# A change to a kernel

A Trainium2 kernel in raw Bass. Each change is traced through the code before it is run; then its result is given, and at the end why.

## The inputs

From the reference program:

~~~python
kernel_name = 'mk_conv_preact_d2_conv_nchw512_13c884'
~~~

The reference program's inputs, by name, type and shape:

~~~text
x: float32 [8, 512, 32, 32]
L0_conv_cv1_w: float32 [512, 512, 1, 1]
L0_conv_cv1_bn: float32 [4, 512]
L0_conv_cv2_w: float32 [512, 1024, 1, 1]
L0_conv_cv2_bn: float32 [4, 512]
L0_conv_m_cv1_w: float32 [2, 256, 256, 3, 3]
L0_conv_m_cv1_bn: float32 [2, 4, 256]
L0_conv_m_qkv_w: float32 [2, 768, 256, 1, 1]
L0_conv_m_rw: float32 [2, 1, 4, 64, 1, 32]
L0_conv_m_rh: float32 [2, 1, 4, 64, 32, 1]
L0_conv_m_cv2_w: float32 [2, 256, 256, 1, 1]
L0_conv_m_cv2_bn: float32 [2, 4, 256]
L1_conv_conv_w: float32 [512, 32, 3, 3]
L1_conv_bn1_gamma: float32 [512]
L1_conv_bn1_beta: float32 [512]
L1_conv_bn2_gamma: float32 [512]
L1_conv_bn2_beta: float32 [512]
L1_conv_prelu_a: float32 [512]
~~~

## The kernel

This version passes the check below. Parts that the changes do not touch are left out, as marked.

~~~python
from contextlib import ExitStack
import concourse.bass as bass
from concourse import mybir
P = 128
F32 = mybir.dt.float32
F32R = mybir.dt.float32r
F16 = mybir.dt.float16
BF16 = mybir.dt.bfloat16
ACT = mybir.ActivationFunctionType
ALU = mybir.AluOpType
AX = mybir.AxisListType
HW, W = 1024, 32
NB = 512
NC = HW // NB
ROWS = NB // W
PW = W + 2
HEADS, HD = 4, 64
SCALE = float(HD) ** -0.5
BN0_EPS, GN_EPS, BN1_EPS = 1e-3, 1e-5, 1e-5
TAPS = 9
KT = 2
W3N, WQN, WMN = KT * TAPS * 256, KT * 768, KT * 256
# ... lines 23 to 28 stand in the diff
    with nc.Block() as block:
        for k, engine in enumerate((block.sync, block.gpsimd, block.scalar, block.vector, block.tensor)):
            @engine
            def _(eng, k=k):
                for s in sems[k::5]:
                    eng.sem_inc(s, 1)
def alone(eng, sem):
    eng.sem_inc(sem, 1)
# ... lines 37 to 43 left out
def split_weights(sems, dram, stage, w_hi, w_lo, cols):
    d_stage, s_hi, s_lo = sems
    n_piece = (cols + PIECE - 1) // PIECE
    span = lambda i: slice(i * PIECE, min(cols, (i + 1) * PIECE))
# ... lines 48 to 65 left out
def program(nc, x, w_cv1, w_b, w_cv2, bn0, rw, rh, w1_rows, w1_t, bn1, out):
    B = x.shape[0]
# ... lines 68 to 73 left out
    with ExitStack() as top:
        def keep(name, shape, dt):
            return top.enter_context(nc.sbuf_tensor(name, shape, dt))
        bank = top.enter_context(nc.psum_tensor("bank", [P, 8, NB], F32))
# ... lines 78 to 86 left out
def phase_a(nc, B, CT, x_v, w_cv1, bn0, y_d, bank, bn_s, bn_o, group_avg, mhalf):
    with ExitStack() as ctx:
        def sb(name, shape, dt):
            return ctx.enter_context(nc.sbuf_tensor("a_" + name, shape, dt))
        def sem(name):
            sems.append(ctx.enter_context(nc.semaphore("a_" + name)))
            return sems[-1]
# ... lines 94 to 102 left out
        stats = sb("stats", [P, CT, NC, 6], F32)
# ... lines 104 to 123 left out
        G8 = CT * NC
        SLOTS = 4
# ... lines 126 to 130 left out
        def _(sp):
# ... lines 132 to 137 left out
            def image(j, u, left):
# ... lines 139 to 144 left out
                for g in range(G8):
                    sp.wait_ge(s_y, 1 + SLOTS + G8 * n + g + 1)
                    alone(sp, s_spare)
                    sp.dma_start(y_d[n, g // NC][:, (g % NC) * NB:(g % NC + 1) * NB],
                                 y_sb[:, g % SLOTS, :]).then_inc(d_y[g % SLOTS], 16)
            images(sp, B, image)
            for i in range(SLOTS):
                sp.wait_ge(d_y[i], 1 + 16 * B * G8 // SLOTS)
        @block.gpsimd
        def _(pool):
# ... lines 155 to 173 left out
        def _(dve):
# ... lines 175 to 187 left out
            def statistics(n, pairs, u):
                dve.wait_ge(d_x[u], 1 + 16 * CT * pairs)
                c = base + LINKS * n
                for t in range(CT):
                    for k in range(NC):
# ... lines 193 to 221 left out
        def _(act):
# ... lines 223 to 226 left out
            def group(n, j, u, g):
                m = g // NC
                act.wait_ge(s_mm, 1 + G8 * n + g + 1)
# ... lines 230 to 232 left out
            act.sem_inc(s_y, SLOTS)
# ... lines 234 to 236 left out
            def image(j, u, left):
                n = 2 * j + u
                for g in range(G8):
                    group(n, j, u, g)
                    if g == 2 and left:
                        act.wait_ge(s_mm, 1 + G8 * n)
# ... lines 243 to 245 left out
        def _(pe):
# ... lines 247 to 252 left out
            def group(n, u, g):
                m, c = g // NC, g % NC
                if g == 0:
                    pe.wait_ge(s_xl, 1 + CT * (n + 1))
                pe.wait_ge(s_y, 1 + G8 * n + g + 1)
                px = slice(c * NB, (c + 1) * NB)
                ps = bank[:, g % SLOTS, :]
                for k in range(CT):
                    wk = slice(k * 512 + m * P, k * 512 + (m + 1) * P)
                    pe.matmul(ps, w_hi[:, wk], xh[:, u, k, px], start=k == 0, stop=False)
                    pe.matmul(ps, w_hi[:, wk], xl[:, u, k, px], start=False, stop=False)
                    mm = pe.matmul(ps, w_lo[:, wk], xh[:, u, k, px], start=False, stop=k == CT - 1)
                mm.then_inc(s_mm, 1)
# ... lines 266 to 270 left out
            def image(j, u, left):
                n = 2 * j + u
                for g in range(G8):
# ... lines 274 to 279 left out
def phase_b(nc, B, w_b, rw, rh, y_d, rs_d, bank, bn_s, bn_o):
    L = w_b.shape[0]
    with ExitStack() as ctx:
        def sb(name, shape, dt):
            return ctx.enter_context(nc.sbuf_tensor("b_" + name, shape, dt))
        def sem(name):
            sems.append(ctx.enter_context(nc.semaphore("b_" + name)))
            return sems[-1]
# ... lines 288 to 295 left out
        y_in = sb("y_in", [P, KT, HW], F32)
        yp_h = sb("yp_h", [P, KT, PW, PW], F32R)
        yp_l = sb("yp_l", [P, KT, PW, PW], F32R)
        z_h = sb("z_h", [P, KT, HW], F32R)
        z_l = sb("z_l", [P, KT, HW], F32R)
# ... lines 301 to 306 left out
        v_h = sb("v_h", [P, 8, 2, 3, HD], F32R)
        v_l = sb("v_l", [P, 8, 2, 3, HD], F32R)
        a_f = sb("a_f", [P, 2, HW], F32)
        a_h = sb("a_h", [P, 2, HW], F32R)
        a_l = sb("a_l", [P, 2, HW], F32R)
# ... lines 312 to 316 left out
        o_h = sb("o_h", [P, KT, HW], F32R)
        o_l = sb("o_l", [P, KT, HW], F32R)
# ... lines 319 to 324 left out
        d_y = sem2("d_y")
        s_yhi, s_ylo = sem("s_yhi"), sem("s_ylo")
        s_cv, s_raw, s_zf, s_zhi, s_zlo = sem("s_cv"), sem("s_raw"), sem("s_zf"), sem("s_zhi"), sem("s_zlo")
        s_qk, s_v = sem("s_qk"), sem("s_v")
        s_qhi, s_qlo = sem("s_qhi"), sem("s_qlo")
        s_kr, s_kf, s_khi, s_klo = sem("s_kr"), sem("s_kf"), sem("s_khi"), sem("s_klo")
# ... lines 331 to 337 stand in the diff
        d_res, s_res, d_out = sem2("d_res"), sem("s_res"), sem2("d_out")
        n_piece = (WBN + PIECE - 1) // PIECE
        w3 = lambda w: w[:, 0:W3N].rearrange("p (k t c) -> p k t c", k=KT, t=TAPS)
        wq = lambda w: w[:, W3N:W3N + WQN].rearrange("p (k c) -> p k c", k=KT)
        wm = lambda w: w[:, W3N + WQN:WBN].rearrange("p (k c) -> p k c", k=KT)
        w3h, w3l, wqh, wql, wmh, wml = w3(w_hi), w3(w_lo), wq(w_hi), wq(w_lo), wm(w_hi), wm(w_lo)
        W_SLOT = [(n_piece + 1) // 2, n_piece // 2]
        def span(i):
            return slice(i * PIECE, min(WBN, (i + 1) * PIECE))
        def own(h):
            return slice(HD * (h % 2), HD * (h % 2) + HD)
        def other(h):
            return own(h + 1)
        def first_other(h):
            return slice(HD * (1 - h % 2), HD * (1 - h % 2) + 1)
        def px(c):
            return slice(c * NB, (c + 1) * NB)
        def two(b0):
            return bank[:, b0:b0 + 2, :].rearrange("p a n -> p (a n)")
# ... lines 357 to 367 left out
        def _(pe):
            CONV_BANK = [2, 3, 4, 5]
            def conv_terms(g):
                c, m = g // 2, g % 2
                co = slice(m * P, (m + 1) * P)
                terms = []
                for k in range(KT):
                    for t in range(TAPS):
                        dy, dx = t // 3, t % 3
                        win = (slice(None), k, slice(dy + ROWS * c, dy + ROWS * (c + 1)), slice(dx, dx + W))
                        terms += [(w3h[:, k, t, co], yp_h[win]), (w3h[:, k, t, co], yp_l[win]),
                                  (w3l[:, k, t, co], yp_h[win])]
                return terms
            def conv(i, g, lo, hi):
                terms = conv_terms(g)
                ps = bank[:, CONV_BANK[g], :].rearrange("p (r c) -> p r c", c=W)
                if lo == 0:
                    pe.wait_ge(s_yhi, 1 + KT * (i + 1))
                    pe.wait_ge(s_ylo, 1 + KT * (i + 1))
                for n in range(lo, min(hi, len(terms))):
                    mm = pe.matmul(ps, terms[n][0], terms[n][1], start=n == 0, stop=n == len(terms) - 1)
                if lo < len(terms) <= hi:
                    mm.then_inc(s_cv, 1)
            def start(l):
                pe.wait_ge(s_const, 2)
                pe.wait_ge(s_const_rows, 3)
                pe.wait_ge(s_whi, 1 + n_piece * (l + 1))
                pe.wait_ge(s_wlo, 1 + n_piece * (l + 1))
                pe.wait_ge(s_cf, 1 + 4 * B * l)
# ... lines 397 to 428 stand in the diff
                        mm = pe.matmul(ps, z_l[:, k, j], wqh[:, k, 512:768], start=False, stop=k == KT - 1)
                mm.then_inc(s_v, 1)
            def max_block(it, h, n, b0):
                for c in range(NC):
                    mm = pe.matmul(bank[:, b0 + c, :], qq[:, h % 2, n:HW:8], kk[:, h % 2, px(c)], start=True, stop=True)
# ... lines 434 to 472 stand in the diff
                pe.wait_ge(d_qq[0], 1 + 16 * (2 * it + p + 1))
                pe.wait_ge(s_khi, 1 + 4 * it + ha + 1)
                pe.wait_ge(s_klo, 1 + 4 * it + ha + 1)
# ... lines 476 to 526 stand in the diff
                pe.wait_ge(s_af, 1 + 32 * (it + 1))
                pe.wait_ge(s_ah, 1 + 32 * (it + 1))
                for g in range(4):
                    c, co = g // 2, slice((g % 2) * P, (g % 2 + 1) * P)
                    for k in range(KT):
                        pe.matmul(bank[:, g, :], wmh[:, k, co], o_h[:, k, px(c)], start=k == 0, stop=False)
                        pe.matmul(bank[:, g, :], wmh[:, k, co], o_l[:, k, px(c)], start=False, stop=False)
# ... lines 534 to 548 stand in the diff
        @block.scalar
        def _(act):
            def z_raw(i, g):
                act.wait_ge(s_cv, 1 + 4 * i + g + 1)
                act.wait_ge(s_zlo, 1 + 4 * i)
                act.activation(zf[:, g, :], bank[:, 2 + g, :], ACT.Copy).then_inc(s_raw, 1)
            def z_silu(i, g):
                m = g % 2
                if g < 2:
                    act.wait_ge(s_raw, 1 + 2 * i + g + 1)
                    src = zf[:, g, :]
                else:
                    act.wait_ge(s_cv, 1 + 4 * i + g + 1)
                    act.wait_ge(s_zlo, 1 + 4 * i + g - 1)
                    src = bank[:, 2 + g, :]
                act.activation(zf[:, m, :], src, ACT.Silu, scale=coef[:, 0, m:m + 1],
# ... lines 565 to 575 left out
            def qk_high(it, p):
                def k_high(h):
                    act.wait_ge(s_kf, 1 + 2 * it + p + 1)
                    act.activation(kk[own(h), h % 2, :], kf[own(h), :], ACT.Copy).then_inc(s_khi, 1)
                def q_high(h):
                    act.wait_ge(s_qk, 1 + 4 * it + 2 * p + 2)
                    act.activation(qq[own(h), h % 2, :], two(0)[own(h)], ACT.Copy).then_inc(s_qhi, 1)
                k_high(2 * p)
                q_high(2 * p)
                q_high(2 * p + 1)
                k_high(2 * p + 1)
            def o_high(it, h):
                act.wait_ge(s_om, 1 + 4 * it + h + 1)
                act.activation(o_h[own(h), h // 2, :], os[own(h), :], ACT.Copy).then_inc(s_ohi, 1)
            def exps(it, h, t):
                T = 32 * it + 8 * h + t
                act.wait_ge(s_lt, 1 + T + 1)
# ... lines 593 to 614 stand in the diff
                for p in range(2):
                    if has_next:
                        z_raw(it + 1, p)
                    exps(it, 2 * p, 0)
                    for h in (2 * p, 2 * p + 1):
                        for t in range(8):
                            if t < 7:
                                exps(it, h, t + 1)
                            elif h % 2 == 0:
# ... lines 624 to 627 left out
                    if p == 0:
                        qk_high(it, 1)
                if has_next:
# ... lines 631 to 636 left out
                for g in range(4):
                    m = g % 2
                    act.wait_ge(s_cm, 1 + 4 * it + g + 1)
                    if g < 2:
                        act.wait_ge(s_al, 1 + 32 * (it + 1))
# ... lines 642 to 647 left out
        def _(dve):
            def z_low(i, g):
                c, m = g // 2, g % 2
                dve.wait_ge(s_zhi, 1 + 4 * i + g + 1)
                dve.tensor_tensor(z_l[:, m, px(c)], zf[:, m, :], f32(z_h[:, m, px(c)]), ALU.subtract).then_inc(s_zlo, 1)
            def y_low(i):
                for k in range(KT):
                    dve.wait_ge(s_yhi, 1 + KT * i + k + 1)
                    dve.tensor_tensor(yp_l[:, k, 1:1 + W, 1:1 + W], y_in[:, k, :].rearrange("p (r c) -> p r c", c=W),
                                      f32(yp_h[:, k, 1:1 + W, 1:1 + W]), ALU.subtract).then_inc(s_ylo, 1)
            def start(l):
                for i in range(n_piece):
                    dve.wait_ge(s_whi, 1 + n_piece * l + i + 1)
                    k = span(i)
                    dve.tensor_tensor(w_lo[:, k], res[:, i % 2, 0:k.stop - k.start], f32(w_hi[:, k]),
                                      ALU.subtract).then_inc(s_wlo, 1)
                dve.wait_ge(s_cf, 1 + 4 * B * l)
                dve.tensor_copy(coef[:, 0, :], bn_s[:, bass.ds(8 + 4 * l, 4)]).then_inc(s_coef, 1)
                dve.tensor_copy(coef[:, 1, :], bn_o[:, bass.ds(8 + 4 * l, 4)]).then_inc(s_coef, 1)
# ... lines 667 to 672 stand in the diff
                    dve.tensor_tensor(qm[own(h), h % 2, :], two(0)[own(h)], f32(qq[own(h), h % 2, :]),
                                      ALU.subtract).then_inc(s_qlo, 1)
                dve.wait_ge(s_qk, 1 + 4 * it + 2 * p + 1)
                dve.wait_ge(s_kr, 1 + 2 * it + p + 1)
                dve.tensor_tensor(kf[:], two(2), kf[:], ALU.add).then_inc(s_kf, 1)
                def k_low(h):
                    dve.wait_ge(s_khi, 1 + 4 * it + h + 1)
                    dve.tensor_tensor(kk[other(h), h % 2, :], kf[own(h), :], f32(kk[own(h), h % 2, :]),
                                      ALU.subtract).then_inc(s_klo, 1)
                k_low(2 * p)
                q_low(2 * p)
                q_low(2 * p + 1)
                k_low(2 * p + 1)
            def reduce_block(it, h, n, b0):
                dve.wait_ge(s_mx, 1 + 32 * it + 8 * h + n + 1)
                dve.tensor_reduce(mt[:, h % 2, n:n + 1], two(b0), AX.X, ALU.max, negate=True).then_inc(s_mr, 1)
            def a_low(it, h, t):
# ... lines 690 to 698 stand in the diff
                dve.wait_ge(d_s8, 1 + 16 * (4 * it + h + 1))
                dve.reciprocal(r8i[:], r8[:]).then_inc(s_rc, 1)
            def o_mult(it, h):
                dve.wait_ge(d_rb, 1 + 16 * (4 * it + h + 1))
                dve.tensor_tensor(os[own(h), :], os[own(h), :], rb[own(h), :], ALU.mult).then_inc(s_om, 1)
            def o_low(it, h):
# ... lines 705 to 707 left out
            for h in range(2):
                dve.memset(f32(qm[other(h), h, :]), 0.0)
                ins = dve.memset(f32(k1[other(h), h, :]), 0.0)
            ins.then_inc(s_const_rows, 1)
            dve.wait_ge(s_const_rows, 2)
            for h in range(2):
# ... lines 714 to 742 stand in the diff
                                o_mult(it, h - 1)
                            if h > 0 and t == 7:
                                o_low(it, h - 1)
                o_recip(it, 3)
                if has_next:
                    z_low(it + 1, 0)
                    z_low(it + 1, 1)
                o_mult(it, 3)
                o_low(it, 3)
# ... lines 752 to 757 stand in the diff
            def copy(dst, src):
                alone(pool, s_spare_pool)
                return pool.tensor_scalar(dst, src, 1.0, None, ALU.mult)
            for t in (yp_h, yp_l):
                pool.memset(f32(t[:]), 0.0)
            pool.memset(f32(v_l[:, :, :, 1, :]), 0.0)
            pool.memset(f32(v_h[:, :, :, 1, :]), 1.0).then_inc(s_const, 1)
            def y_high(i):
                for k in range(KT):
                    pool.wait_ge(d_y[k], 1 + 16 * (i + 1))
                    pool.wait_ge(s_cv, 1 + 4 * i)
                    copy(yp_h[:, k, 1:1 + W, 1:1 + W],
                         y_in[:, k, :].rearrange("p (r c) -> p r c", c=W)).then_inc(s_yhi, 1)
            def z_high(i, g):
                c, m = g // 2, g % 2
                pool.wait_ge(s_zf, 1 + 4 * i + g + 1)
                copy(z_h[:, m, px(c)], zf[:, m, :]).then_inc(s_zhi, 1)
            def k_rel(it, p):
                pool.wait_ge(s_klo, 1 + 4 * it + 2 * p)
                pool.wait_ge(s_om, 1 + 4 * it + p)
                pool.tensor_tensor(kf[:].rearrange("p (r c) -> p r c", c=W),
                                   rhs[:, p, :].unsqueeze(2).to_broadcast([P, W, W]),
                                   rws[:, p, :].unsqueeze(1).to_broadcast([P, W, W]), ALU.add).then_inc(s_kr, 1)
            def start(l):
                pool.wait_ge(s_const, 2)
                pool.wait_ge(d_r, 1 + 32 * (l + 1))
# ... lines 784 to 797 stand in the diff
                    pool.tensor_tensor(res[:, g % 2, :], res[:, g % 2, :], a_f[:, g % 2, 0:NB],
                                       ALU.add).then_inc(s_res, 1)
            layers(pool, start, image)
        @block.sync
        def _(sp):
            def load_y(l, i, b):
                alone(sp, s_spare)
                for k in range(KT):
                    sp.dma_start(y_in[:, k, :], y_d[b, 2 + KT * l + k]).then_inc(d_y[k], 16)
            def start(l):
# ... lines 808 to 814 left out
                sp.wait_ge(s_ylo, 1 + KT * B * l)
# ... lines 816 to 823 left out
                sp.wait_ge(s_ylo, 1 + KT * (B * l + 1))
# ... lines 825 to 827 left out
            def stacks(it, p):
                for h in (2 * p, 2 * p + 1):
                    sp.wait_ge(s_qhi, 1 + 4 * it + h + 1)
                    sp.dma_start(f32(qq[other(h), h % 2, :]), f32(qq[own(h), h % 2, :])).then_inc(d_qq[h % 2], 16)
                for h in (2 * p, 2 * p + 1):
                    sp.wait_ge(s_khi, 1 + 4 * it + h + 1)
                    sp.dma_start(f32(k1[own(h), h % 2, :]), f32(kk[own(h), h % 2, :])).then_inc(d_k1[h % 2], 16)
            def max_row(it, h):
                sp.wait_ge(s_mr, 1 + 32 * it + 8 * h + 8)
                sp.wait_ge(s_qlo, 1 + 4 * it + h + 1)
                sp.dma_start(f32(qm[first_other(h), h % 2, :]).rearrange("o (p c) -> o p c", c=8),
                             f32(mt[:, h % 2, :])).then_inc(d_m[h % 2], 16)
            def sums(it, h):
                sp.wait_ge(s_os, 1 + 4 * it + h + 1)
# ... lines 842 to 847 left out
            def load_res(l, b, g):
                c, m = g // 2, g % 2
                alone(sp, s_spare)
                sp.dma_start(res[:, g % 2, :], y_d[b, 2 + KT * l + m][:, px(c)]).then_inc(d_res[g % 2], 16)
            def image(it, l, b, has_next, has_next2):
# ... lines 853 to 867 left out
                if has_next2:
                    sp.wait_ge(s_ylo, 1 + KT * (it + 2))
# ... lines 870 to 872 left out
                for g in range(4):
# ... lines 874 to 876 left out
                    sp.dma_start(y_d[b, 4 + KT * l + m][:, px(c)], res[:, m, :]).then_inc(d_out[m], 16)
# ... lines 878 to 883 left out
def phase_d(nc, B, CT, x_v, w_cv2, y_d, x1_d, bank, bn_s, bn_o, x1_mv):
    K8 = 8
    G8 = CT * NC
    with ExitStack() as ctx:
        def sb(name, shape, dt):
            return ctx.enter_context(nc.sbuf_tensor("d_" + name, shape, dt))
        def sem(name):
            sems.append(ctx.enter_context(nc.semaphore("d_" + name)))
            return sems[-1]
# ... lines 893 to 903 left out
        stats = sb("stats", [P, CT, NC, 6], F32)
# ... lines 905 to 910 left out
        s_mm, s_sf, s_x1, s_st, s_ag = sem("s_mm"), sem("s_sf"), sem("s_x1"), sem("s_st"), sem("s_ag")
# ... lines 912 to 918 left out
        def _(sp):
# ... lines 920 to 922 left out
            def load_x(n, g):
                alone(sp, s_spare)
                sp.dma_start(xr[:, g % XS, :], x_v[n, g // NC][:, (g % NC) * NB:(g % NC + 1) * NB]).then_inc(d_x[g % XS], 16)
# ... lines 926 to 933 left out
            def image(j, u, left):
                n = 2 * j + u
                for g in range(G8):
# ... lines 937 to 939 left out
                    sp.wait_ge(s_x1, 1 + G8 * n + g + 1)
                    alone(sp, s_spare)
                    sp.dma_start(x1_d[n, g // NC][:, (g % NC) * NB:(g % NC + 1) * NB], xr[:, g % XS, :]).then_inc(d_o[g % XS], 16)
                    if g >= 1 and g - 1 + XS < G8:
                        q = g - 1
                        sp.wait_ge(d_o[q % XS], 1 + 32 * n + 16 * (q // XS + 1))
                        sp.wait_ge(s_st, 1 + G8 * n + q + 1)
                        load_x(n, q + XS)
                    if g >= XS + 1 and left:
                        q = g - 1
                        sp.wait_ge(d_o[q % XS], 1 + 32 * n + 16 * (q // XS + 1))
                        sp.wait_ge(s_st, 1 + G8 * n + q + 1)
                        load_x(n + 1, q - XS)
                if left:
                    q = G8 - 1
                    sp.wait_ge(d_o[q % XS], 1 + 32 * n + 16 * (q // XS + 1))
                    sp.wait_ge(s_st, 1 + G8 * n + q + 1)
                    load_x(n + 1, q - XS)
            images(sp, B, image)
            for i in range(XS):
                sp.wait_ge(d_o[i], 1 + 16 * B * G8 // XS)
        @block.scalar
        def _(act):
# ... lines 963 to 968 stand in the diff
            for k in range(YS, K8):
                high(0, 0, k)
            def image(j, u, left):
                n = 2 * j + u
                for g in range(G8):
                    m = g // NC
                    act.wait_ge(s_mm, 1 + G8 * n + g + 1)
                    act.wait_ge(s_x1, 1 + G8 * n + max(g - 1, 0))
                    act.activation(sf[:, g % 2, :], bank[:, g % 8, :], ACT.Silu, scale=bn_s[:, 4 + m:5 + m],
                                   bias=bn_o[:, 4 + m:5 + m]).then_inc(s_sf, 1)
# ... lines 979 to 982 left out
        def _(dve):
# ... lines 984 to 991 left out
            def image(j, u, left):
                n = 2 * j + u
                for g in range(G8):
                    if left:
                        low(n + 1, 1 - u, g)
                    dve.wait_ge(s_x1, 1 + G8 * n + g + 1)
                    dve.wait_ge(s_mv, 1 + n)
                    dve.bn_stats(stats[:, g // NC, g % NC, :], xr[:, g % XS, :]).then_inc(s_st, 1)
                dve.wait_ge(s_st, 1 + G8 * (n + 1))
# ... lines 1001 to 1004 left out
                dve.wait_ge(s_ag, 1 + n + 1)
                dve.tensor_copy(x1_mv[:, bass.ds(n, 1), :, :].rearrange("p o t s -> p (o t s)"),
                                mv[:].rearrange("p t s -> p (t s)")).then_inc(s_mv, 1)
            images(dve, B, image)
        @block.gpsimd
        def _(pool):
# ... lines 1011 to 1017 stand in the diff
        @block.tensor
        def _(pe):
            pe.wait_ge(s_whi, 1 + n_piece)
            pe.wait_ge(s_wlo, 1 + n_piece)
            def image(j, u, left):
                n = 2 * j + u
# ... lines 1024 to 1030 stand in the diff
                        wk = slice(k * 512 + m * P, k * 512 + (m + 1) * P)
                        pe.matmul(bank[:, g, :], w_hi[:, wk], yh[:, u, k, px], start=k == 0, stop=False)
                        pe.matmul(bank[:, g, :], w_hi[:, wk], yl[:, u, k, px], start=False, stop=False)
                        mm = pe.matmul(bank[:, g, :], w_lo[:, wk], yh[:, u, k, px], start=False, stop=k == K8 - 1)
                    mm.then_inc(s_mm, 1)
            images(pe, B, image)
def phase_l(nc, B, CT, w1_rows, w1_t, bn1, x1_d, out_v, bank, group_avg, mhalf, x1_mv):
    N = B * CT
    CIN = 32
    with ExitStack() as ctx:
        def sb(name, shape, dt):
            return ctx.enter_context(nc.sbuf_tensor("l_" + name, shape, dt))
        def sem(name):
            sems.append(ctx.enter_context(nc.semaphore("l_" + name)))
            return sems[-1]
# ... lines 1046 to 1071 left out
        hst = sb("hst", [P, CT, B * NC, 6], F32)
# ... lines 1073 to 1081 left out
        s_sg, s_mm, s_h, s_hs = sem("s_sg"), sem("s_mm"), sem("s_h"), sem("s_hs")
# ... lines 1083 to 1087 left out
        G8 = CT * NC
        def h_chunk(n, g):
            return h[:, g // NC, bass.ds(n, 1), (g % NC) * NB:(g % NC + 1) * NB].rearrange("p o n -> p (o n)")
# ... lines 1091 to 1095 left out
        def _(sp):
# ... lines 1097 to 1126 left out
        def _(dve):
# ... lines 1128 to 1133 left out
            def rsqrt(dst, src, eps):
                rsq[0] += 1
                dve.tensor_scalar(t1[:, 0:src.free_size()], src, eps, None, ALU.add).then_inc(s_eps, 1)
                dve.wait_ge(s_rs, 1 + rsq[0])
                link(dve.tensor_copy(dst, t2[:, 0:src.free_size()]))
# ... lines 1139 to 1172 left out
            link(dve.tensor_tensor(wr[:], wr[:], wmv[:, :, 0:1].to_broadcast([P, CT, n_w]), ALU.subtract))
            link(dve.tensor_reduce(wab[:], wr[:], AX.X, ALU.add, apply_absolute_value=True))
            link(dve.tensor_scalar(sw[:], wmv[:, :, 1], float(n_w) / (n_w - 1), None, ALU.mult))
            rsqrt(sw[:], sw[:], 0.0)
            link(dve.tensor_tensor(sw[:], sw[:], wab[:], ALU.mult))
            link(dve.tensor_scalar(sw[:], sw[:], 1.0 / n_w, None, ALU.mult))
# ... lines 1179 to 1185 stand in the diff
            dve.wait_ge(s_hs, 1 + G8 * B)
            for t in range(CT):
                ins = dve.bn_aggr(hmv[:, t, :], hst[:, t, :, :])
            link(ins)
            link(dve.tensor_tensor(v1[:], sw[:], sw[:], ALU.mult))
            link(dve.tensor_tensor(v1[:], v1[:], hmv[:, :, 1], ALU.mult))
# ... lines 1192 to 1197 left out
            def image(j, u, left):
                n = 2 * j + u
                for t in range(CT):
                    T = CT * n + t
                    ut, pt = u_[:, t % 2, :], p_[:, t % 2, :]
                    dve.wait_ge(s_u, 1 + T + 1)
                    dve.scalar_tensor_tensor(ut, h[:, t, bass.ds(n, 1), :].rearrange("p o n -> p (o n)"),
                                             a2[:, t:t + 1], ut, ALU.mult, ALU.add).then_inc(s_v, 1)
                    dve.wait_ge(s_v, 1 + T + 1)
                    dve.wait_ge(s_o, 1 + CT * n + max(0, t - 1))
                    dve.tensor_scalar(pt, ut, 0.0, bnp[:, 4, t:t + 1], ALU.min, ALU.mult).then_inc(s_q, 1)
                    dve.wait_ge(s_q, 1 + T + 1)
# ... lines 1210 to 1212 left out
        def _(pool):
# ... lines 1214 to 1225 left out
        def _(act):
            act.wait_ge(d_w, 49)
            act.wait_ge(s_wz, 3)
            for g in range(4):
                rows = slice(32 * g, 32 * g + 32)
                act.activation(wb[rows, :, :, 32 * g:32 * g + 32], wt[rows, :, :, :], ACT.Sign).then_inc(s_wb, 1)
            act.wait_ge(s_aff, 2)
            def signs(j, u):
                n = 2 * j + u
                act.wait_ge(d_x[u], 1 + 16 * CT * (j + 1))
                for t in range(CT):
                    act.activation(sg[:, u, t, 1:1 + W, 1:1 + W], xs[:, u, t, :].rearrange("p (r c) -> p r c", c=W),
                                   ACT.Sign, scale=sa[:, bass.ds(n, 1), t], bias=sc[:, bass.ds(n, 1), t]).then_inc(s_sg, 1)
            signs(0, 0)
            def conv_out(j, u, left):
                n = 2 * j + u
                if left:
                    act.wait_ge(s_mm, 1 + G8 * n)
                    signs(j + u, 1 - u)
                for g in range(G8):
                    act.wait_ge(s_mm, 1 + G8 * n + g + 1)
                    act.activation(h_chunk(n, g), bank[:, g, :], ACT.Copy).then_inc(s_h, 1)
            images(act, B, conv_out)
# ... lines 1249 to 1258 left out
        def _(pe):
            pe.wait_ge(s_gs, 2)
            pe.matmul(bank[:, 7, 0:N], group_avg[:], flat(cm), start=True, stop=True).then_inc(s_gm, 1)
            pe.wait_ge(s_gs, 3)
            pe.matmul(bank[:, 7, 64:64 + N], group_avg[:], flat(sa), start=True, stop=True).then_inc(s_gm, 1)
            pe.wait_ge(s_wb, 5)
            pe.wait_ge(s_eps, 2)
            def image(j, u, left):
# ... lines 1267 to 1273 stand in the diff
                        mm = pe.matmul(bank[:, g, :].rearrange("p (r c) -> p r c", c=W), wb[:, t, k, :],
                                       sg[:, u, t, dy + ROWS * c:dy + ROWS * (c + 1), dx:dx + W],
                                       start=k == 0, stop=k == TAPS - 1)
                    mm.then_inc(s_mm, 1)
            images(pe, B, image)
def kernel(x, L0_conv_cv1_w, L0_conv_cv1_bn, L0_conv_cv2_w, L0_conv_cv2_bn, L0_conv_m_cv1_w, L0_conv_m_cv1_bn,
# ... lines 1280 to 1286 left out
    B, C = shape[0], shape[1]
# ... lines 1288 to 1323 left out
~~~

## The check

Each version is built for the chip and then run in the instruction-level simulator with its race detector on. The run must end, and the outputs must be finite and agree with the reference within bounds. A version can fail by a data race, a semaphore race, a deadlock, NaN or inf, wrong values, a read of memory that it has not written, or a refusal by the build. The simulator fills memory that was never written with NaN and refuses most reads of bytes that still belong to an earlier tile. The race detector takes semaphore waits and drains, with what follows from them, as order. Queue order serves between TensorE's matmuls and transposes, except in the row-tile case below; on another engine it does not order a compute instruction's write after an earlier compute instruction's read, whatever the distance. It also counts as data races, when nothing orders them, two engines on one PSUM bank and 32-partition quadrant, reads included; two matmuls from different row tiles of one tiling mode into one bank and quadrant; and two Pool instructions in which different Q7 cores both read or both write the same 16 partitions, the cores being counted from each operand's start partition. A wait on an engine's compute instruction covers its earlier compute instructions. Most reads of SBUF or PSUM bytes last written under another tensor's name are refused, padding included.

## Change 1, to the kernel above

~~~diff
--- before.py
+++ after.py
@@ -23,6 +23,7 @@
 WBN = W3N + WQN + WMN
 PIECE = 512
 MAX_AT = [2, 1, 1, 2, 1, 1, 0, 0]
+LEAD, STEP = [8, 16], [4, 3]
 def f32(ap):
     return ap.bitcast(F32)
 def start_at_one(nc, sems):
@@ -331,7 +332,8 @@
         d_qq, d_k1, d_m = sem2("d_qq"), sem2("d_k1"), sem2("d_m")
         s_vhi, s_vlo = sem("s_vhi"), sem("s_vlo")
         s_mx, s_mr = sem("s_mx"), sem("s_mr")
-        s_lt, s_af, s_ah, s_al, s_av = sem("s_lt"), sem("s_af"), sem("s_ah"), sem("s_al"), sem("s_av")
+        s_lt, s_af, s_ah, s_al = sem("s_lt"), sem("s_af"), sem("s_ah"), sem("s_al")
+        s_avh, s_avl = sem("s_avh"), sem("s_avl")
         s_os, d_s8, s_rc, d_rc, d_rb = sem("s_os"), sem("d_s8"), sem("s_rc"), sem("d_rc"), sem("d_rb")
         s_om, s_ohi, s_olo = sem("s_om"), sem("s_ohi"), sem("s_olo")
         s_cm, s_cf = sem("s_cm"), sem("s_cf")
@@ -397,32 +399,30 @@
                 pe.wait_ge(s_mr, 1 + 32 * B * l)
                 for g in range(4):
                     conv(l * B, g, 0, 54)
-            def qk(it, p):
-                if p == 0:
-                    pe.wait_ge(s_zhi, 1 + 4 * (it + 1))
-                    pe.wait_ge(s_zlo, 1 + 4 * (it + 1))
+            def qk(it, p, part, c):
+                if c == 0 and p == 0:
                     pe.wait_ge(s_cf, 1 + 4 * it)
-                else:
-                    pe.wait_ge(s_af, 1 + 32 * it + 16)
-                    pe.wait_ge(s_ah, 1 + 32 * it + 16)
-                for part in (1, 0):
-                    co = slice(part * 256 + p * P, part * 256 + (p + 1) * P)
-                    for c in range(NC):
-                        ps = bank[:, 2 * part + c, :]
-                        for k in range(KT):
-                            pe.matmul(ps, wqh[:, k, co], z_h[:, k, px(c)], start=k == 0, stop=False)
-                            pe.matmul(ps, wqh[:, k, co], z_l[:, k, px(c)], start=False, stop=False)
-                            mm = pe.matmul(ps, wql[:, k, co], z_h[:, k, px(c)], start=False, stop=k == KT - 1)
+                elif c == 0:
+                    pe.wait_ge(s_af, 1 + 32 * it + 15 + part)
+                    pe.wait_ge(s_ah, 1 + 32 * it + 15 + part)
+                co = slice(part * 256 + p * P, part * 256 + (p + 1) * P)
+                ps = bank[:, 2 * part + c, :]
+                for k in range(KT):
+                    pe.matmul(ps, wqh[:, k, co], z_h[:, k, px(c)], start=k == 0, stop=False)
+                    pe.matmul(ps, wqh[:, k, co], z_l[:, k, px(c)], start=False, stop=False)
+                    mm = pe.matmul(ps, wql[:, k, co], z_h[:, k, px(c)], start=False, stop=k == KT - 1)
+                if c == NC - 1:
                     mm.then_inc(s_qk, 1)
             def values(it, half):
                 if half == 0:
+                    pe.wait_ge(s_zhi, 1 + 4 * (it + 1))
+                    pe.wait_ge(s_zlo, 1 + 4 * (it + 1))
                     pe.wait_ge(s_os, 1 + 4 * it)
                 else:
-                    pe.wait_ge(s_qhi, 1 + 4 * it + 2)
-                    pe.wait_ge(s_qlo, 1 + 4 * it + 2)
+                    pe.wait_ge(s_mr, 1 + 32 * it)
                 for jb in range(4):
                     j = slice((4 * half + jb) * P, (4 * half + jb + 1) * P)
-                    ps = bank[:, (6 if half == 0 else 0) + jb // 2, (jb % 2) * 256:(jb % 2 + 1) * 256]
+                    ps = bank[:, (6 if half == 0 else 4) + jb // 2, (jb % 2) * 256:(jb % 2 + 1) * 256]
                     for k in range(KT):
                         pe.matmul(ps, z_h[:, k, j], wqh[:, k, 512:768], start=k == 0, stop=False)
                         pe.matmul(ps, z_h[:, k, j], wql[:, k, 512:768], start=False, stop=False)
@@ -434,39 +434,40 @@
                 mm.then_inc(s_mx, 1)
             def logits(it, h, t):
                 b0 = 2 * (t % 2)
-                if t == 0:
-                    pe.wait_ge(d_m[h % 2], 1 + 16 * (2 * it + h // 2 + 1))
-                    pe.wait_ge(s_qlo, 1 + 4 * it + h + 1)
-                    pe.wait_ge(d_k1[h % 2], 1 + 16 * (2 * it + h // 2 + 1))
                 if t >= 2 or h % 2 == 1:
                     pe.wait_ge(s_af, 1 + 32 * it + 8 * h + t - 1)
                     pe.wait_ge(s_ah, 1 + 32 * it + 8 * h + t - 1)
                 j = slice(t * P, (t + 1) * P)
                 for c in range(NC):
                     pe.matmul(bank[:, b0 + c, :], kk[:, h % 2, j], qq[:, h % 2, px(c)], start=True, stop=False)
+                if t == 0:
+                    pe.wait_ge(s_qlo, 1 + 4 * it + h + 1)
+                    pe.wait_ge(d_k1[h % 2], 1 + 16 * (2 * it + h // 2 + 1))
+                    pe.wait_ge(d_m[h % 2], 1 + 16 * (2 * it + h // 2 + 1))
                 for c in range(NC):
                     mm = pe.matmul(bank[:, b0 + c, :], k1[:, h % 2, j], qm[:, h % 2, px(c)], start=False, stop=True)
                 mm.then_inc(s_lt, 1)
-            def weighted(it, h, t):
-                T = 32 * it + 8 * h + t
-                first, last = t == 0, t == 7
+            def weighted_high(it, h, t):
                 if h % 2 == 0:
-                    vh = v_h[:, t, h // 2, 0:2, :].rearrange("p s c -> p (s c)")
                     vl, rows = v_l[:, t, h // 2, 0, :], slice(0, HD)
                 else:
-                    vh = v_h[:, t, h // 2, 1:3, :].rearrange("p s c -> p (s c)")
                     vl, rows = v_l[:, t, h // 2, 1:3, :].rearrange("p s c -> p (s c)"), slice(0, P)
-                pe.wait_ge(s_ah, 1 + T + 1)
+                vh = v_h[:, t, h // 2, h % 2:h % 2 + 2, :].rearrange("p s c -> p (s c)")
+                pe.wait_ge(s_ah, 1 + 32 * it + 8 * h + t + 1)
                 for c in range(NC):
-                    pe.matmul(bank[:, 6 + c, :], vh, a_h[:, t % 2, px(c)], start=first, stop=False)
+                    pe.matmul(bank[:, 6 + c, :], vh, a_h[:, t % 2, px(c)], start=t == 0, stop=False)
                 for c in range(NC):
-                    pe.matmul(bank[rows, 6 + c, :], vl, a_h[:, t % 2, px(c)], start=False, stop=False)
-                pe.wait_ge(s_al, 1 + T + 1)
+                    mm = pe.matmul(bank[rows, 6 + c, :], vl, a_h[:, t % 2, px(c)], start=False, stop=False)
+                mm.then_inc(s_avh, 1)
+            def weighted_low(it, h, t):
+                vh = v_h[:, t, h // 2, h % 2:h % 2 + 2, :].rearrange("p s c -> p (s c)")
+                pe.wait_ge(s_al, 1 + 32 * it + 8 * h + t + 1)
                 for c in range(NC):
-                    mm = pe.matmul(bank[:, 6 + c, :], vh, a_l[:, t % 2, px(c)], start=False, stop=last)
-                mm.then_inc(s_av, 1)
-            def pair(it, p, filler, lead, step):
+                    mm = pe.matmul(bank[:, 6 + c, :], vh, a_l[:, t % 2, px(c)], start=False, stop=t == 7)
+                mm.then_inc(s_avl, 1)
+            def pair(it, p, filler):
                 ha, hb = 2 * p, 2 * p + 1
+                lead, step = LEAD[p], STEP[p]
                 if filler:
                     pe.wait_ge(s_kf, 1 + 2 * it + p + 1)
                     conv(*filler, 0, lead)
@@ -476,51 +477,59 @@
                 for n in range(8):
                     m = 32 * it + 8 * ha + n
                     if n == 0:
-                        pe.wait_ge(s_mr, 1 + m)
+                        pe.wait_ge(s_qhi, 1 + 4 * it + hb + 1)
+                        pe.wait_ge(s_qlo, 1 + 4 * it + hb + 1)
+                    elif n == 1 and p == 0:
+                        pe.wait_ge(s_vhi, 1 + 2 * it + 1)
+                        pe.wait_ge(s_vlo, 1 + 2 * it + 1)
                     elif n == 1:
-                        if p == 0:
-                            pe.wait_ge(s_vhi, 1 + 2 * it + 1)
-                            pe.wait_ge(s_vlo, 1 + 2 * it + 1)
-                        else:
-                            pe.wait_ge(s_os, 1 + 4 * it + ha)
+                        pe.wait_ge(s_os, 1 + 4 * it + ha)
                     else:
                         pe.wait_ge(s_mr, 1 + m - 1)
-                    max_block(it, ha, n, 4 if n % 2 == 0 else 6)
+                    max_block(it, ha, n, 0 if n % 2 == 0 else 6)
                     if filler:
                         conv(*filler, lead + n * step, lead + (n + 1) * step)
                 if filler:
                     conv(*filler, lead + 8 * step, 54)
-                if p == 0:
-                    pe.wait_ge(s_vhi, 1 + 2 * it + 2)
-                    pe.wait_ge(s_vlo, 1 + 2 * it + 2)
-                pe.wait_ge(s_qhi, 1 + 4 * it + hb + 1)
-                pe.wait_ge(s_qlo, 1 + 4 * it + hb + 1)
+                pe.wait_ge(s_mr, 1 + 32 * it + 8 * ha + 7)
                 logits(it, ha, 0)
                 pe.wait_ge(s_kf, 1 + 2 * it + p + 1)
                 if filler:
                     pe.wait_ge(s_raw, 1 + 2 * (it + 1) + p + 1)
                 n = 0
+                def max_of_second():
+                    if n == 0:
+                        pe.wait_ge(d_qq[1], 1 + 16 * (2 * it + p + 1))
+                        pe.wait_ge(s_khi, 1 + 4 * it + hb + 1)
+                        pe.wait_ge(s_klo, 1 + 4 * it + hb + 1)
+                        if p == 0:
+                            pe.wait_ge(s_vhi, 1 + 2 * it + 2)
+                            pe.wait_ge(s_vlo, 1 + 2 * it + 2)
+                    else:
+                        pe.wait_ge(s_mr, 1 + 32 * it + 8 * hb + n)
+                    max_block(it, hb, n, 4)
                 for h in (ha, hb):
                     for t in range(8):
-                        if h == ha:
-                            for _ in range(MAX_AT[t]):
-                                if n == 0:
-                                    pe.wait_ge(d_qq[1], 1 + 16 * (2 * it + p + 1))
-                                    pe.wait_ge(s_khi, 1 + 4 * it + hb + 1)
-                                    pe.wait_ge(s_klo, 1 + 4 * it + hb + 1)
-                                pe.wait_ge(s_mr, 1 + 32 * it + 8 * hb + n)
-                                max_block(it, hb, n, 4)
-                                n += 1
+                        blocks = MAX_AT[t] if h == ha else 0
+                        if blocks > 0:
+                            max_of_second()
+                            n += 1
+                        if h == hb and t == 0:
+                            weighted_low(it, ha, 7)
                         if t < 7:
                             logits(it, h, t + 1)
                         elif h == ha:
                             logits(it, hb, 0)
-                        if t == 0:
-                            if h == ha:
-                                pe.wait_ge(s_mr, 1 + 32 * it + 8 * ha + 8)
-                            else:
-                                pe.wait_ge(s_os, 1 + 4 * it + h)
-                        weighted(it, h, t)
+                        if t == 0 and h == ha:
+                            pe.wait_ge(s_mr, 1 + 32 * it + 8 * ha + 8)
+                        elif t == 0:
+                            pe.wait_ge(s_os, 1 + 4 * it + h)
+                        weighted_high(it, h, t)
+                        if blocks > 1:
+                            max_of_second()
+                            n += 1
+                        if t > 0:
+                            weighted_low(it, h, t - 1)
             def out_conv(it):
                 pe.wait_ge(s_ohi, 1 + 4 * (it + 1))
                 pe.wait_ge(s_olo, 1 + 4 * (it + 1))
@@ -534,15 +543,24 @@
                         mm = pe.matmul(bank[:, g, :], wml[:, k, co], o_h[:, k, px(c)], start=False, stop=k == KT - 1)
                     mm.then_inc(s_cm, 1)
             def image(it, l, b, has_next, has_next2):
-                qk(it, 0)
                 values(it, 0)
+                for part in (1, 0):
+                    for c in range(NC):
+                        qk(it, 0, part, c)
                 values(it, 1)
-                pair(it, 0, (it + 1, 0) if has_next else None, 0, 6)
-                qk(it, 1)
-                pair(it, 1, (it + 1, 1) if has_next else None, 20, 4)
+                pair(it, 0, (it + 1, 0) if has_next else None)
+                qk(it, 1, 1, 0)
+                weighted_low(it, 1, 7)
+                qk(it, 1, 1, 1)
+                for c in range(NC):
+                    qk(it, 1, 0, c)
+                pair(it, 1, (it + 1, 1) if has_next else None)
                 if has_next:
                     pe.wait_ge(s_mr, 1 + 32 * (it + 1))
-                    conv(it + 1, 2, 0, 54)
+                    conv(it + 1, 2, 0, 8)
+                weighted_low(it, 3, 7)
+                if has_next:
+                    conv(it + 1, 2, 8, 54)
                     conv(it + 1, 3, 0, 54)
                 out_conv(it)
             layers(pe, start, image)
@@ -593,22 +611,23 @@
                 if t < 2 and h == 0:
                     act.wait_ge(s_al, 1 + 32 * it)
                     act.wait_ge(s_res, 1 + 4 * it)
-                    act.wait_ge(s_av, 1 + 32 * it)
+                    act.wait_ge(s_avh, 1 + 32 * it)
                 else:
                     act.wait_ge(s_al, 1 + T - 1)
                 act.activation(a_f[:, t % 2, :], two(2 * (t % 2)), ACT.Exp, scale=SCALE).then_inc(s_af, 1)
                 if not (t < 2 and h == 0):
-                    act.wait_ge(s_av, 1 + T - 1)
+                    act.wait_ge(s_avh, 1 + T - 1)
                 act.activation(a_h[:, t % 2, :], two(2 * (t % 2)), ACT.Exp, scale=SCALE).then_inc(s_ah, 1)
             def o_out(it, h):
-                act.wait_ge(s_av, 1 + 32 * it + 8 * h + 8)
+                act.wait_ge(s_avl, 1 + 32 * it + 8 * h + 8)
                 act.wait_ge(s_olo, 1 + 4 * it + h)
                 act.activation(os[:], two(6), ACT.Copy).then_inc(s_os, 1)
             def image(it, l, b, has_next, has_next2):
-                qk_high(it, 0)
                 for half in range(2):
+                    if half == 1:
+                        qk_high(it, 0)
                     act.wait_ge(s_v, 1 + 2 * it + half + 1)
-                    src = two(6 if half == 0 else 0).rearrange("p (b e s c) -> p b e s c", b=4, e=2, s=2)
+                    src = two(6 if half == 0 else 4).rearrange("p (b e s c) -> p b e s c", b=4, e=2, s=2)
                     for e in range(2):
                         ins = act.activation(v_h[:, 4 * half:4 * half + 4, :, 2 * e, :], src[:, :, e, :, :], ACT.Copy)
                     ins.then_inc(s_vhi, 1)
@@ -667,6 +686,7 @@
                 y_low(l * B)
                 for g in range(4):
                     z_low(l * B, g)
+                y_low(l * B + 1)
             def qk_out(it, p):
                 def q_low(h):
                     dve.wait_ge(s_qhi, 1 + 4 * it + h + 1)
@@ -690,9 +710,9 @@
                 T = 32 * it + 8 * h + t
                 dve.wait_ge(s_ah, 1 + T + 1)
                 if not (h == 0 and t < 2):
-                    dve.wait_ge(s_av, 1 + T - 1)
+                    dve.wait_ge(s_avl, 1 + T - 1)
                 else:
-                    dve.wait_ge(s_av, 1 + 32 * it)
+                    dve.wait_ge(s_avl, 1 + 32 * it)
                 dve.tensor_tensor(a_l[:, t % 2, :], a_f[:, t % 2, :], f32(a_h[:, t % 2, :]),
                                   ALU.subtract).then_inc(s_al, 1)
             def o_recip(it, h):
@@ -714,29 +734,31 @@
                 ins = dve.memset(f32(k1[first_other(h), h, :]), 1.0)
             ins.then_inc(s_const_rows, 1)
             def image(it, l, b, has_next, has_next2):
-                qk_out(it, 0)
                 for half in range(2):
+                    if half == 1:
+                        qk_out(it, 0)
                     dve.wait_ge(s_vhi, 1 + 2 * it + half + 1)
-                    src = two(6 if half == 0 else 0).rearrange("p (b e s c) -> p b e s c", b=4, e=2, s=2)
+                    src = two(6 if half == 0 else 4).rearrange("p (b e s c) -> p b e s c", b=4, e=2, s=2)
                     for e in range(2):
                         blocks = (slice(None), slice(4 * half, 4 * half + 4), slice(None), 2 * e, slice(None))
                         ins = dve.tensor_tensor(v_l[blocks], src[:, :, e, :, :], f32(v_h[blocks]), ALU.subtract)
                     ins.then_inc(s_vlo, 1)
-                if has_next:
-                    y_low(it + 1)
                 for p in range(2):
                     if p == 1:
                         qk_out(it, 1)
                     for n in range(8):
-                        reduce_block(it, 2 * p, n, 4 if n % 2 == 0 else 6)
+                        reduce_block(it, 2 * p, n, 0 if n % 2 == 0 else 6)
                     n = 0
                     for h in (2 * p, 2 * p + 1):
                         for t in range(8):
+                            blocks = MAX_AT[t] if h % 2 == 0 else 0
+                            if blocks > 0:
+                                reduce_block(it, h + 1, n, 4)
+                                n += 1
                             a_low(it, h, t)
-                            if h % 2 == 0:
-                                for _ in range(MAX_AT[t]):
-                                    reduce_block(it, h + 1, n, 4)
-                                    n += 1
+                            if blocks > 1:
+                                reduce_block(it, h + 1, n, 4)
+                                n += 1
                             if h > 0 and t == 1:
                                 o_recip(it, h - 1)
                             if h > 0 and t == 5:
@@ -752,6 +774,8 @@
                 if has_next:
                     z_low(it + 1, 2)
                     z_low(it + 1, 3)
+                if has_next2:
+                    y_low(it + 2)
             layers(dve, start, image)
         @block.gpsimd
         def _(pool):
@@ -784,14 +808,15 @@
                 y_high(l * B)
                 for g in range(4):
                     z_high(l * B, g)
+                y_high(l * B + 1)
             def image(it, l, b, has_next, has_next2):
                 k_rel(it, 0)
-                if has_next:
-                    y_high(it + 1)
                 k_rel(it, 1)
                 if has_next:
                     for g in range(4):
                         z_high(it + 1, g)
+                if has_next2:
+                    y_high(it + 2)
                 for g in range(4):
                     pool.wait_ge(s_cf, 1 + 4 * it + g + 1)
                     pool.wait_ge(d_res[g % 2], 1 + 16 * (2 * it + g // 2 + 1))
@@ -963,6 +988,7 @@
             def high(n, u, k):
                 act.wait_ge(d_y[k % YS], 1 + 32 * n + 16 * (k // YS + 1))
                 act.activation(yh[:, u, k, :], yin[:, k % YS, :], ACT.Copy).then_inc(s_yh, 1)
+            act.sem_inc(s_sf, G8)
             for k in range(YS):
                 high(0, 0, k)
             hi_w(act)
@@ -1011,7 +1037,7 @@
             def image(j, u, left):
                 n = 2 * j + u
                 for g in range(G8):
-                    pool.wait_ge(s_sf, 1 + G8 * n + g + 1)
+                    pool.wait_ge(s_sf, 1 + G8 + G8 * n + g + 1)
                     pool.wait_ge(d_x[g % XS], 1 + 32 * n + 16 * (g // XS + 1))
                     pool.tensor_tensor(xr[:, g % XS, :], xr[:, g % XS, :], sf[:, g % 2, :], ALU.add).then_inc(s_x1, 1)
             images(pool, B, image)
@@ -1024,7 +1050,7 @@
                 for g in range(G8):
                     m, c = g // NC, g % NC
                     px = slice(c * NB, (c + 1) * NB)
-                    pe.wait_ge(s_sf, 1 + G8 * n)
+                    pe.wait_ge(s_sf, 1 + G8 * n + g + 1)
                     for k in range(K8):
                         if g == 0:
                             pe.wait_ge(s_yl, 1 + K8 * n + k + 1)
@@ -1179,7 +1205,7 @@
             def stats(j, u, left):
                 n = 2 * j + u
                 for g in range(G8):
-                    dve.wait_ge(s_h, 1 + G8 * n + g + 1)
+                    dve.wait_ge(s_h, 1 + G8 + G8 * n + g + 1)
                     dve.bn_stats(hst[:, g // NC, bass.ds(NC * n + g % NC, 1), :].rearrange("p o s -> p (o s)"),
                                  h_chunk(n, g)).then_inc(s_hs, 1)
             images(dve, B, stats)
@@ -1267,7 +1293,7 @@
                 n = 2 * j + u
                 for g in range(G8):
                     t, c = g // NC, g % NC
-                    pe.wait_ge(s_h, 1 + G8 * n)
+                    pe.wait_ge(s_h, 1 + G8 * n + g + 1)
                     pe.wait_ge(s_sg, 1 + CT * n + t + 1)
                     for k in range(TAPS):
                         dy, dx = k // 3, k % 3
~~~

### Trace

1. Hunks in order.
- `LEAD, STEP` are added as constants.
- `s_av` splits into `s_avh` and `s_avl`.
- PE `qk` is cut per part and chunk. `values` half 1 moves from banks 0,1 to 4,5 and waits on `s_mr`.
- `logits` waits move. `weighted` splits into high and low.
- `pair`'s max blocks move from banks 4/6 to 0/6, and `max_of_second` is new.
- `image` on PE is reordered.
- ACT/DVE: `s_avh`/`s_avl` waits, source bank 4 for half 1, and `qk_high`/`qk_out` between the halves.
- DVE/Pool: `y_low`/`y_high` run one image earlier.
- phase_d: `act.sem_inc(s_sf, G8)`, with Pool and PE waits shifted.
- phase_l: the DVE wait on `s_h` gains G8, and the PE wait gains `g + 1`.

2. Banks 0,1. `qk` part 0 fills them; `q_high` (ACT) and `q_low` (DVE) read them. Is max block n=0 ordered after those reads? It waits `s_qhi` and `s_qlo` at 1+4it+hb+1, which covers both heads. Blocks n>=2 wait `s_mr` at 1+m-1, so block n-2 has been reduced. `logits(it, ha, 0)` waits 8ha+7, so block 6 has left bank 0. `logits(hb,0)` waits `s_af` and `s_ah` at 8hb-1, so the exps through (ha,6) are done. Closed.

3. Banks 6,7. Values half 0 waits `s_os` at 1+4it. Block n=1 waits `s_vhi`/`s_vlo` 2it+1 at p=0 and `s_os` 4it+2 at p=1. The first `weighted_high(ha,0)` waits `s_mr` 8ha+8. `weighted_high(hb,0)`, with start set, waits `s_os` 4it+h; `o_out` for that waits `s_avl` 8h, and the low of (ha,7) is issued just before. Closed.

4. Banks 4,5. Values half 1 follow conv groups 2 and 3, whose readers are `z_silu`. `values(it,0)` has already waited `s_zlo` 4(it+1), which follows those reads. Old reduces are covered by `s_mr` 1+32it. The first `max_of_second` at p=0 waits `s_vhi`/`s_vlo` 2it+2. At p=1 the blocks of h=1 are covered by the earlier waits on `s_mr` in the same pair. `conv(it+1, 2, 0, 8)` waits `s_mr` 32(it+1). Closed.

5. Banks 2,3. `qk(it,1,1,0)` waits `s_af`/`s_ah` 16. The part 0 call waits only 15, but 16 has already been met. The filler waits `s_kf`; `logits(h,1)` comes after `s_kf` and `s_raw`. Conv ranges: p=0 gives 0..8, steps of 4 to 40, then 40..54; p=1 gives 0..16, steps of 3 to 40, then 54. Terms are 2*9*3=54, so each group increments `s_cv` once. The split 0..8, 8..54 also increments once.

6. `a_h`, `a_l`. At T the ACT rewrite of `a_h` waits `s_al` T-1 and `s_avh` T-1, so low subtraction and high matmuls of T-2 are done. `weighted_low` does not read `a_h`. The DVE rewrite of `a_l` waits `s_avl` T-1, hence low T-2. No overlap.

7. Does the new order lock in phase_b? t=0: PE issues max 0, logits 1, high 0, then max 1 (needs reduce 0); DVE does reduce 0, `a_low` 0, reduce 1. t=3 (two blocks): max 4, logits 4, high 3, max 5, low 2; DVE does reduce 4, `a_low` 3 (needs low 1, already issued), reduce 5. t=7: logits(hb,0) needs `d_m[1]`, and all eight reduces ended at t=5; low 6 follows. At hb, t=0, low (ha,7) needs `a_low` (ha,7), which is not blocked. The ACT lines around `o_out` (624 to 627) are left out. The printed lines show no cycle.

8. `qk_high`/`qk_out` between halves: ACT half 0 needs `s_v` from `values(it,0)`; DVE then takes `s_qk`, and PE issues `values(it,1)` on `s_mr` alone. No cycle. `logits` starts with `kk` and `qq`; `d_qq`, `s_khi`, `s_klo` have been waited on for both heads, and `qm`/`k1` are guarded before their matmuls.

9. `y_high(it+2)` waits `s_cv` 1+4(it+2), met by PE's conv(it+1,3) in image it. SP loads y of it+2 after `s_ylo` 1+KT(it+2), which is `y_low(it+1)`, now issued one image sooner. In `start`, `y_high(l*B+1)` needs conv of l*B, which PE `start` issues. The counts agree.

10. phase_d. `s_sf` starts at 1 and gets a credit of G8. PE group g of image n waits 1+G8n+g+1, meaning the activation of group g in image n-1. For n=0 the credit gives 1+G8, enough for g=7 with G8=8. Pool's wait 1+G8+G8n+g+1 is the real activation. `act.sem_inc` stands before ACT's first `high`, so PE starts. Balanced.

11. phase_l makes the same shift. DVE waits `s_h` 1+G8+G8n+g+1 and PE waits `s_h` 1+G8n+g+1. Is the matching credit on `s_h` present? Printed ACT code runs from `act.wait_ge(d_w, 49)` through `images(act, B, conv_out)`, and its only increment of `s_h` is the activation's `.then_inc(s_h, 1)`. Could an unseen line hold a credit? Diff offsets settle whether one was added: 1011 to 1037, 1024 to 1050, 1179 to 1205 and 1267 to 1293 are all +26, so nothing was inserted between. Could it already exist? Before the change, DVE waited `s_h` 1+G8n+g+1 before reading `h_chunk`; an old credit of G8 would have let that read run ahead of its write, which the passing version did not do.

12. First trip, n=0, g=0. `s_h` is 1. PE waits for 2 before its first conv matmul. ACT in `conv_out` waits `s_mm` 1+0+0+1 = 2 before the activation that would raise `s_h`. `s_mm` rises only after that PE matmul group; the earlier PE matmuls raise `s_gm`. PE and ACT wait on each other for ever. Even past this, the DVE wait for the last group would be 1+G8+G8B against a final count of 1+G8B.

13. Weighing: phases a to d show no race or missing wait in the printed lines. The phase_l lock is certain on every schedule and depends on no timing. The forecast is that the run stops in phase_l, PE on `s_h` and ACT on `s_mm`.

Verdict before the run: it deadlocks (chance of passing: 2 in 100).

### Result

The version deadlocked.

~~~text
DeadlockException: Deadlock detected!
simulate(): machine quiescent with 6 timeline(s) still parked — deadlock:
  Core 0: ACT waits for PE, PE waits for ACT.
  The program has branches, so an instruction said to be still to come may never run.
  Core 0: ACT is stuck at I-12267 (FusedRegOps, just before kernel.py:1273): l_s_mm (Sem220) is 1 and must be >= 2. PE I-11533 (Matmult, kernel.py:1300) would add 1, but comes 9 instructions after I-12301, where PE is stuck; 31 more instructions would add to it.
  Core 0: PE is stuck at I-12301 (FusedRegOps, just before kernel.py:1300): l_s_h (Sem221) is 1 and must be >= 2. ACT I-11141 (Activation, kernel.py:1273) would add 1, but comes 1 instruction after I-12267, where ACT is stuck; 31 more instructions would add to it.
  Core 0: SP is stuck at I-10147 (EventSemaphore, just before kernel.py:1129): l_s_sg (Sem219) is 9 and must be >= 13. ACT I-11104 (Activation, kernel.py:1263) adds 1 on each pass of its loop, and ACT is stuck in that loop at I-12267; 11 more instructions would add to it.
  Core 0: PL is stuck at I-10997 (TensorTensor, kernel.py:1244): l_s_eps (Sem210) is 4 and must be >= 5. DVE I-10778 (TensorScalarPtr, kernel.py:1162) would add 1, but comes 75 instructions after I-12232, where DVE is stuck.
  Core 0: DVE is stuck at I-12232 (FusedRegOps, just before kernel.py:1209): l_s_h (Sem221) is 1 and must be >= 10. ACT I-11141 (Activation, kernel.py:1273) would add 1, but comes 1 instruction after I-12267, where ACT is stuck; 31 more instructions would add to it.
~~~

## Trying a fix

Steps 11 and 12 found this fault. `l_s_h` is 1 where PE needs 2 and DVE needs 10, and ACT sees `l_s_mm` at 1 where it needs 2. A repair must supply the missing credit of G8 on `s_h`; one ACT increment serves both shifted waits.

~~~diff
--- before.py
+++ after.py
@@ -1251,4 +1251,5 @@
         @block.scalar
         def _(act):
+            act.sem_inc(s_h, G8)
             act.wait_ge(d_w, 49)
             act.wait_ge(s_wz, 3)
~~~

With the credit, PE passes all groups of image 0 and then waits for the activation that emptied the same bank one image earlier. The DVE wait counts credit and own activation, and its last value, 1+G8+G8B, is reached. ACT issues the credit before its activations, so the uncounted increments stay ordered. The risks are an unprinted wait on `s_h` and a race that the lock hid; both look small, since the other phases traced clean. Chance of passing: 90 in 100.

The patched version passed the check.

The run confirms that the one credit of G8 on `s_h` ends the lock and that no race it hid appears; the patched version was not run on a chip. The patch cures the fault, adds no further order and gives up no part of the change: PE still waits group by group. The printed lines show no other place to mend. The run tested all hunks together, so none is proven alone.

## Why change 1 failed

The rule is the code's own arithmetic: a wait shifted by a credit holds only if some engine posts that credit, and each wait of the first trip must be met by increments that do not themselves depend on that wait. Before the change PE waited `1 + G8 * n`, which the start value met at n=0. A chip would hang too: the Trainium skill on debugging hangs lists unsatisfiable semaphore waits as a cause (not run on a chip).

The trace in hindsight. The forecast of a deadlock was right, by the real cause. Step 11 decided it, by the search for the credit and the diff offsets, and step 12 followed it to the cycle; its final counts recount.

Step 11's argument that no old credit existed rested on inference over left-out lines; the message settles it, with `s_h` still at its start value. Step 7 left ACT's `o_out` placement open, and step 9's load of image it+2 rested on left-out lines. The failing run parked in phase_l, and the patched version passed with the phase_b changes in it, so neither led to a deadlock in simulation.

To carry over. When a change shifts waits on a semaphore by a credit, find the increment that posts the credit for each semaphore shifted, and work out the first trip: a sibling phase having its credit says nothing about this one.
